# A change to a kernel

A Trainium2 kernel in raw Bass. Each change is traced through the code before it is run; then its result is given, and at the end why.

## The inputs

From the reference program:

~~~python
kernel_name = 'mk_vit_tower_cls_d1_tok_img512_r4_086c2f'
~~~

The reference program's inputs, by name, type and shape:

~~~text
x: float32 [64, 2, 104, 104]
cls_tok: float32 [1, 1, 128]
L0_tok_gamma: float32 [10, 104, 104]
L0_tok_beta: float32 [10, 104, 104]
L0_tok_W: float32 [128, 10, 8, 8]
L0_tok_b: float32 [128]
L0_attn_Wq: float32 [128, 128]
L0_attn_Wk: float32 [128, 128]
L0_attn_Wv: float32 [128, 128]
L0_attn_memory0: float32 [128, 128]
L0_ffn_W: float32 [7, 160, 160]
L0_ffn_b: float32 [7, 160]
~~~

## The kernel

This version passes the check below. Parts that the changes do not touch are left out, as marked.

~~~python
from contextlib import ExitStack
import concourse.bass as bass
from concourse import mybir
F32 = mybir.dt.float32
F32R = mybir.dt.float32r
ALU = mybir.AluOpType
ACT = mybir.ActivationFunctionType
AX = mybir.AxisListType
P = 128
B = 64
E = 128
S = 104
HALF = 4
N = S // (2 * HALF)
PATCHES = N * N
SHIFTS = 5
LR = 0.01
LN_EPS = 1e-5
TOK_EPS = 1e-7
PIXELS = 2 * SHIFTS * S * S
TILES = (PATCHES + 1) // 2
PER_GROUP = 4
GROUPS = (TILES + PER_GROUP - 1) // PER_GROUP
TOKENS = 2 * PER_GROUP
COLS = TOKENS * B
EARLY = 5
LEAD = 2
START = -LEAD * PER_GROUP
CONV_END = 71
ROW_SLOTS = 4
ROW = (N + N + 1) * B
RING = 2 * N
G_SLOTS = 10
VALUE_SLOTS = 8
STATE_SLOTS = 8
H_SLOTS = 5
H2_SLOTS = 6
OUT_SLOTS = 6
PRODUCTS = 3
TERM_ROWS = PRODUCTS * TOKENS * 2
STAT_CHUNKS = [(0, 16), (16, 16), (32, 20), (52, 16), (68, 16), (84, 12), (96, 8)]
STATS = [(0, 4, "mid", 3), (100, 4, "mid", 3), (0, 4, "edge", 2), (100, 4, "edge", 2),
         (4, 48, "edge", 3), (52, 44, "edge", 3), (96, 4, "edge", 3)] + [(4 * q, 4, "mid", 5) for q in range(1, 25)]
WQ, WK, WV, MEM, IDENT, SAME = range(6)
def tokens_of(g):
    return range(TOKENS * g, min(TOKENS * g + TOKENS, PATCHES))
def tiles_of(g):
    return range(PER_GROUP * g, min(PER_GROUP * g + PER_GROUP, TILES))
TOP, BOTTOM = 3, 1
LAST_ROW = N * (N - 1)
# ... lines 51 to 64 left out
def conv_items(g):
    return [(g, s, a, n) for s in range(SHIFTS) for a, n in pieces(g, s)]
LATE_ITEMS = [item for g in range(EARLY, GROUPS) for item in conv_items(g)]
LATE_COST = [n for _, _, _, n in LATE_ITEMS]
FIRST = (2, 2, 1, 1, 1, 1, 1, 1)
def late_item_step(i):
    if i < sum(FIRST):
        return START + next(k for k in range(len(FIRST)) if i < sum(FIRST[:k + 1]))
    return int(sum(LATE_COST[sum(FIRST):i]) / sum(LATE_COST[sum(FIRST):]) * CONV_END)
ITEM_STEPS = [late_item_step(i) for i in range(len(LATE_ITEMS))]
GROUP_STEP = {g: max(st for (gi, _, _, _), st in zip(LATE_ITEMS, ITEM_STEPS) if gi == g) for g in range(EARLY, GROUPS)}
def last_group_of_row(r):
    return (N * r + N - 1) // TOKENS
TAIL = PER_GROUP * (GROUPS - 4)
BACK = 4
def sum_step(t):
    return t - t % PER_GROUP + 1 + t % PER_GROUP // 2
def add_step(g):
    return PER_GROUP * g + 2 * PER_GROUP - 1
def affine_step(g):
    return add_step(g) + 1 + PER_GROUP
def finish_step(t):
    return affine_step(t // PER_GROUP) + 1 + t % PER_GROUP
LAST = GROUPS - 2
LAST_TILES = range(PER_GROUP * LAST, TILES)
EARLY_ROWS = 4
BY_SCALAR = ((2, 4), (3, 4), (4, 3), (4, 4))
ROW_4_TOKENS = {-7: (3, 0, 5), -6: (3, 5, 4), -4: (3, 9, 4), -3: (4, 0, 4), -2: (4, 4, 4), -1: (4, 8, 5)}
EARLY_TOKENS = TOKENS * EARLY
CORNER = 3 * N
def pool_scales(r, s):
    return SHIFTS * (r - 1) + s + 1 - len([at for at in BY_SCALAR if at <= (r, s)])
FIRST_SCALES = (-7, -5, -4, -3, -2)
def scale_step(r, s):
    if r == EARLY_ROWS:
        return FIRST_SCALES[s]
    g = last_group_of_row(r - 2)
    steps = [st for (gi, si, _, _), st in zip(LATE_ITEMS, ITEM_STEPS) if gi == g and si == s]
    return 1 + max(steps)
LATE_SCALES = [(r, s, scale_step(r, s)) for r in range(EARLY_ROWS, N) for s in range(SHIFTS)
               if (r, s) not in BY_SCALAR + ((N - 1, BOTTOM + 1),)]
def tower(nc, x_rows, x_windows, first_offsets, first_gamma, gamma, beta, weight, top_weight, last_row, smalls, bias, owners, cls_tok,
          out, parked):
    with ExitStack() as ctx:
        def sb(name, shape, dtype=F32):
            return ctx.enter_context(nc.sbuf_tensor(name, shape, dtype))
        def pb(name):
            return ctx.enter_context(nc.psum_tensor(name, [P, 512], F32))
        def sem(name):
            return ctx.enter_context(nc.semaphore(name))
# ... lines 115 to 164 left out
        last_var = sb("last_var", [P, PER_GROUP + 1])
# ... lines 166 to 175 left out
        conv_ps = [pb("conv0"), pb("conv1")]
        turn_ps = pb("turn")
        vr_ps = pb("vr_ps")
        first_ps = pb("first_ps")
        out_ps = pb("outs")
        dve_ps = pb("dve")
        second_ps = pb("second_ps")
# ... lines 183 to 241 left out
        g_ready = sem("g_ready")
# ... lines 243 to 253 left out
        vr_ready = sem("vr_ready")
        cls_state_done = sem("cls_state_done")
        first_done = sem("first_done")
        second_done = sem("second_done")
        state_ready = sem("state_ready")
        out_done = sem("out_done")
        h2_ready = sem("h2_ready")
        ln2_stats_ready = sem("ln2_stats_ready")
        ln2_mv_ready = sem("ln2_mv_ready")
# ... lines 263 to 266 left out
        last_three_ready = sem("last_three_ready")
        out_scaled = sem("out_scaled")
        pool_h2_ready = sem("pool_h2_ready")
        last_stored = sem("last_stored")
        def tile_no(t):
            return t + 2
        def states_to(t):
            return 1 + 2 * (t + 1)
        def gain_of(t):
            return ln2_gain[:, ln2_col(t):ln2_col(t) + 1]
        def shift_of(t):
            return ln2_shift[:, ln2_col(t):ln2_col(t) + 1]
        def out_bank(g):
            return {LAST - 1: turn_ps, LAST: conv_ps[0], LAST + 1: vr_ps}.get(g, out_ps)
        def turn_bank(g):
            return turn_ps if g <= LAST else conv_ps[0]
        def vr_bank(t):
            if t in (1, 3):
                return second_ps
            return conv_ps[1] if t >= TAIL + PER_GROUP and t % 2 == 0 else vr_ps
        def rho_of(t):
            return last_rstd[:, t - LAST_TILES[0]:t - LAST_TILES[0] + 1] if t in LAST_TILES else rstd[
                :, t // PER_GROUP, t % PER_GROUP:t % PER_GROUP + 1]
        def high_of(g):
            return last_high[:] if g > LAST else g_high[:, g % 2, 0:len(tiles_of(g)) * E]
        def low_of(g):
            return last_low[:] if g > LAST else g_low[:, g % 2, 0:len(tiles_of(g)) * E]
        def ln2_tiles(g):
            return LAST_TILES if g == LAST else tiles_of(g)
        def ln2_part(buf, g):
            return buf[:, g + BACK, PER_GROUP:PER_GROUP + len(ln2_tiles(g)) + (g == 0)]
        def banks_of(t):
            g = t // PER_GROUP
            if g == LAST - 1:
                return turn_ps, conv_ps[0]
            return (conv_ps[1], None) if g > LAST else (first_ps, second_ps)
        def ln2_col(t):
            return t if t < PER_GROUP else t + 1
        def ln2_cols(g):
            return ln2_col(ln2_tiles(g)[0]), ln2_col(ln2_tiles(g)[-1]) + (2 if g == 0 else 1)
        def last_cols(part):
            return (ln2_col(LAST_TILES[0]), ln2_col(LAST_TILES[3])) if part == 0 else (ln2_col(LAST_TILES[3]), ln2_col(TILES - 1) + 1)
        def last_part(buf, part):
            at = PER_GROUP + 3 * part
            return buf[:, LAST + BACK, at:at + 3 - part]
        def wait_scaled(eng, s, a, n):
            last = (a + n - 1) // N
            if a // N == 0:
                eng.wait_ge(scaled_first, s + 1)
            if a + n - 1 == CORNER:
                eng.wait_ge(corner_scaled, s + 1)
                last -= 1
            if (last, s) in BY_SCALAR:
                eng.wait_ge(scaled_by_scalar, BY_SCALAR.index((last, s)) + 1)
            elif last > 0:
                eng.wait_ge(scaled_rows, pool_scales(last, s))
        def wait_group(eng, g):
            if g < EARLY:
                eng.wait_ge(g_whole, g + 1)
            else:
                eng.wait_ge(g_ready, g + 1)
        def tile_of(buf, slots, t):
            at = (t % PER_GROUP) * E
            return buf[t // PER_GROUP % slots][:, at:at + E]
        def scale_shift(eng, r, s):
            offsets = (r if s < 3 else r - 1) % ROW_SLOTS
            right = N + (s - 1) % 2
            window = rows[:, r % ROW_SLOTS, 0:N] if s == 0 else rows[:, offsets, right:right + N]
            skip = 1 if r * N == CORNER else 0
            gains = gam_first[:, s] if r == 0 else gam[:, s, r * N + skip:r * N + N]
            if (r, s) == (N - 1, BOTTOM):
                gains = bottom[:, E:E + N]
            at = r % 2 * N
            return eng.tensor_tensor(scaled[:, s, at + skip:at + N], window[:, skip:N],
                                     gains.unsqueeze(2).to_broadcast([P, N - skip, B]), ALU.mult)
# ... lines 342 to 344 left out
            def load_row(r):
                if r >= ROW_SLOTS:
                    sp.wait_ge(scaled_rows, pool_scales(r - 3, SHIFTS - 1))
                    sp.wait_ge(scaled_by_scalar, len([at for at in BY_SCALAR if at[0] <= r - 3]))
                    if r - 3 >= CORNER // N:
                        sp.wait_ge(corner_scaled, SHIFTS)
                sp.dma_start(rows[:, r % ROW_SLOTS], x_windows[:, r]).then_inc(row_in[r % ROW_SLOTS], 16)
            def load_images(i):
                row, count = STAT_CHUNKS[i]
                sp.dma_start(images[:, row:row + count], x_rows[:, row:row + count]).then_inc(images_in[i], 16)
            def store(g):
                sp.wait_ge(result_ready, g + 1)
                count = len(tiles_of(g))
                block_of = result[g % OUT_SLOTS].rearrange("p (k e) -> p k e", e=E)
                for half in range(2):
                    sp.dma_start(out[:, bass.ds(1 + TOKENS * g + half, count, 2)],
                                 block_of[half * B:half * B + B, 0:count]).then_inc(stored[g % OUT_SLOTS], 16)
# ... lines 362 to 415 left out
        def _(pe):
            def conv(item):
                g, s, a, n = item
                if s == 0 and a == tokens_of(g)[0] and g >= 2:
                    pe.wait_ge(g_ready, g - 1)
                wait_scaled(pe, s, a, n)
                at, first = (a - tokens_of(g)[0]) * B, s == 0 and a == tokens_of(g)[0]
# ... lines 423 to 438 left out
            def conv_shifts(g, a, z):
                for item in conv_items(g):
                    if a <= item[1] < z:
                        conv(item)
            def late_conv(t, half):
                share = [i for i, st in enumerate(ITEM_STEPS) if st == t]
                mid = (len(share) + 1) // 2
                for i in share[:mid] if half == 0 else share[mid:]:
                    conv(LATE_ITEMS[i])
            def early(g):
                if g > 0:
                    pe.wait_ge(g_whole, g)
                    pe.wait_ge(h_ready, g)
                pe.matmul(turn_ps[:, 0:COLS], terms[:, g], own_scales[:], start=True, stop=True).then_inc(early_terms, 1)
            def turn(g):
                wait_group(pe, g)
                if 0 < g <= LAST:
                    pe.wait_ge(h_ready, g)
                for i in range(len(tiles_of(g))):
                    last = pe.transpose(turn_bank(g)[:, i * E:i * E + E], g_t[:, g % G_SLOTS, i * E:i * E + E],
                                        small[:, IDENT])
                last.then_inc(turned, 1)
            def vr(t):
                g, at = t // PER_GROUP, (t % PER_GROUP) * E
                pe.wait_ge(low_ready, g + 1)
                pe.wait_ge(vr_ready, tile_no(t) - (2 if t >= TAIL + PER_GROUP or 0 < t < PER_GROUP else 1))
                for i, (x, w) in enumerate(((low_of(g), w_high), (high_of(g), w_low), (high_of(g), w_high))):
                    last = pe.matmul(vr_bank(t)[:, 0:2 * E], x[:, at:at + E], w[:], start=(i == 0), stop=(i == 2))
                last.then_inc(vr_done, 1)
            def products(g):
                tiles = tiles_of(g)
                pe.wait_ge(vr_ready, tile_no(tiles[-1]))
                for t in tiles:
                    at, slot = (t % PER_GROUP) * E, t % VALUE_SLOTS
                    first_bank, second_bank = banks_of(t)
                    first = pe.matmul(first_bank[:, at:at + E], values[0:B, slot, 0], values[0:B, slot, 1], start=True,
                                      stop=True, skip_group_check=True)
                    if t < TILES - 1:
                        second = pe.matmul(second_bank[:, at:at + E], values[B:P, slot, 0], values[B:P, slot, 1], start=True,
                                           stop=True, skip_group_check=True)
                first.then_inc(first_done, len(tiles))
                if tiles[-1] < TILES - 1:
                    second.then_inc(second_done, len(tiles))
            def reads(g):
                tiles = tiles_of(g)
                for t in tiles:
                    at = (t % PER_GROUP) * E
                    pe.wait_ge(state_ready, min(states_to(t), states_to(TILES - 1) - 1))
                    for half in range(2 if t < TILES - 1 else 1):
                        a = half * B
                        last = pe.matmul(out_bank(g)[a:a + B, at:at + E], g_t[:, g % G_SLOTS, at + a:at + a + B],
                                         state[:, t % STATE_SLOTS, half], start=True, stop=True, skip_group_check=True)
                last.then_inc(out_done, len(tiles))
            def step(t):
                g, i = t // PER_GROUP, t % PER_GROUP
                if t == START:
                    late_conv(t, 0)
                if i == 0 and g + LEAD < GROUPS:
                    turn(g + LEAD)
                if t > START:
                    late_conv(t, 0)
                if t + PER_GROUP >= 0:
                    vr(t + PER_GROUP)
                if t == TAIL - 1:
                    turn(LAST)
                if i == 1 and g + LEAD + 1 < EARLY:
                    early(g + LEAD + 1)
                late_conv(t, 1)
                if i == 0 and g >= 0:
                    if g > 0:
                        pe.wait_ge(state_ready, states_to(t - 1))
                    products(g)
                    if g > 0:
                        pe.wait_ge(h2_ready, tile_no(t - PER_GROUP - 1))
                        reads(g - 1)
            def tail():
                g = TAIL // PER_GROUP
                pe.wait_ge(state_ready, states_to(TAIL - 1))
                products(g)
                turn(LAST + 1)
                vr(TAIL + 4)
                vr(TAIL + 5)
                pe.wait_ge(h2_ready, tile_no(TAIL - PER_GROUP - 1))
                reads(g - 1)
                vr(TAIL + 6)
                vr(TAIL + 7)
                pe.wait_ge(h_ready, GROUPS)
                products(g + 1)
                vr(TAIL + 8)
                vr(TAIL + 9)
                pe.wait_ge(out_scaled, PER_GROUP)
                reads(g)
                vr(TAIL + 10)
                vr(TAIL + 11)
                pe.wait_ge(state_ready, states_to(TAIL + 3))
                products(LAST)
                vr(TAIL + 12)
                products(LAST + 1)
                pe.wait_ge(state_ready, states_to(TAIL + 7))
                reads(g + 1)
                reads(LAST)
                reads(LAST + 1)
            pe.wait_ge(weight_in, 16)
            conv_shifts(0, 0, SHIFTS)
            pe.wait_ge(small_in, 16)
            pe.wait_ge(gamma_in, 16)
            pe.wait_ge(beta_in, 16)
            pe.wait_ge(ones_ready, 1)
            pe.wait_ge(owners_in, 32)
            for blk, ps in enumerate((turn_ps, second_ps)):
                count = P if blk == 0 else PATCHES - P
                for kind, table in enumerate((bet, gam)):
# ... lines 551 to 558 left out
            pe.wait_ge(centered, 3)
            pe.matmul(out_ps[:, 0:E], wk_c[:], wq_c[:], start=True, stop=True, skip_group_check=True)
            pe.matmul(out_ps[:, E:2 * E], center[:], small[:, WV], start=True, stop=True,
                      skip_group_check=True).then_inc(products_done, 1)
            pe.matmul(first_ps[:, 0:E], wq_c[:], small[:, MEM], start=True, stop=False, skip_group_check=True)
            conv_shifts(1, 0, SHIFTS)
            pe.wait_ge(cls_t_ready, 1)
            pe.wait_ge(w_vr_ready, 2)
            pe.matmul(vr_ps[:, 0:2 * E], cls_t[:], w_vr[:], start=True, stop=True).then_inc(vr_done, 1)
            pe.wait_ge(table_low_ready, 2)
            pe.wait_ge(picks_ready, 2)
# ... lines 570 to 595 left out
            conv_shifts(EARLY - 1, 4, SHIFTS)
            pe.wait_ge(state_ready, 1)
            pe.matmul(out_ps[:, 0:E], cls_t[:], state[:, STATE_SLOTS - 1, 1], start=True,
                      stop=True).then_inc(out_done, 1)
# ... lines 600 to 603 left out
        def _(act):
            def group_out(g):
                cols = len(tokens_of(g)) * B
                if g < EARLY:
                    act.wait_ge(conv_step, SHIFTS * (g + 1))
                else:
                    act.wait_ge(group_done, g - EARLY + 1)
                if g >= G_SLOTS:
                    act.wait_ge(out_done, tile_no(tiles_of(g - G_SLOTS)[-1]))
                act.copy(g_t[:, g % G_SLOTS, 0:cols], conv_ps[g % 2][:, 0:cols]).then_inc(g_ready, 1)
            def scale_token(t, s):
                r, j = t // N, t % N
                window = rows[:, r % ROW_SLOTS, j] if s == 0 else rows[
                    :, (r if s < 3 else r - 1) % ROW_SLOTS, N + (s - 1) % 2 + j]
                return act.activation(scaled[:, s, t % RING], window, ACT.Identity, scale=gam[:, s, t:t + 1])
            def scale_here(r, s):
                for j in range(1 if r * N == CORNER else 0, N):
                    last = scale_part(r, s, j)
                last.then_inc(scaled_by_scalar, 1)
            def scale_part(r, s, j):
                act.wait_ge(row_in[r % ROW_SLOTS], 16 * (r // ROW_SLOTS + 1))
                act.wait_ge(gamma_in, 16)
                act.wait_ge(conv_step, SHIFTS * last_group_of_row(r - 2) + s + 1)
                return scale_token(r * N + j, s)
            def high(g):
                wait_group(act, g)
                if 2 <= g <= LAST:
                    act.wait_ge(vr_done, tile_no(tiles_of(g - 2)[-1]))
                act.copy(high_of(g), g_t[:, g % G_SLOTS, 0:len(tiles_of(g)) * E]).then_inc(high_ready, 1)
            def rows_out(g):
                act.wait_ge(turned, g + 1)
                if g >= H_SLOTS:
                    act.wait_ge(h2_ready, tile_no(tiles_of(g - H_SLOTS)[-1]))
                cols = len(tiles_of(g)) * E
                act.activation(h[g % H_SLOTS][:, 0:cols], turn_bank(g)[:, 0:cols], ACT.Identity,
                               scale=moments[:, 4:5]).then_inc(h_ready, 1)
            def values_out(t):
                act.wait_ge(vr_done, tile_no(t))
                act.wait_ge(rho_ready, min(t // PER_GROUP, LAST) + 2)
                act.activation(values[:, t % VALUE_SLOTS].rearrange("p a e -> p (a e)"), vr_bank(t)[:, 0:2 * E], ACT.Identity,
                               scale=rho_of(t)).then_inc(vr_ready, 1)
            def finish(t):
                g = t // PER_GROUP
                act.wait_ge(ln2_affine_ready, LAST + 2 if t in LAST_TILES[3:] else min(g, LAST) + 1)
                if t == tiles_of(g)[0] and g >= OUT_SLOTS:
                    act.wait_ge(stored[g % OUT_SLOTS], 32 * (g // OUT_SLOTS))
                return act.activation(tile_of(result, OUT_SLOTS, t), tile_of(h2, H2_SLOTS, t), ACT.Identity,
                                      scale=gain_of(t), bias=shift_of(t))
            def finish_next(t):
                last = finish(t)
                if t % PER_GROUP == PER_GROUP - 1:
                    last.then_inc(result_ready, 1)
            def out_copy(t):
                g, at = t // PER_GROUP, (t % PER_GROUP) * E
                act.wait_ge(out_done, tile_no(tiles_of(g)[-1]))
                act.activation(tile_of(h2, H2_SLOTS, t), out_bank(g)[:, at:at + E], ACT.Identity,
                               scale=rho_of(t)).then_inc(out_scaled, 1)
            def finish_cls():
                act.wait_ge(ln2_affine_ready, 1)
                act.activation(cls_result[:], cls_h2[:], ACT.Identity, scale=ln2_gain[:, PER_GROUP:PER_GROUP + 1],
                               bias=ln2_shift[:, PER_GROUP:PER_GROUP + 1])
            def step(t):
                g, i = t // PER_GROUP, t % PER_GROUP
                if i == 0 and g + LEAD < GROUPS:
                    high(g + LEAD)
                if t < 0 and i == 0:
                    rows_out(g + LEAD)
                if t + PER_GROUP >= 0:
                    values_out(t + PER_GROUP)
                if t >= 0 and i == 0 and g + LEAD < GROUPS:
                    rows_out(g + LEAD)
                if t in ROW_4_TOKENS:
                    s, first, count = ROW_4_TOKENS[t]
# ... lines 677 to 680 left out
                if t == finish_step(0):
                    finish_cls()
                for k in range(TILES):
                    if finish_step(k) == t < TAIL - 2:
                        finish_next(k)
                for done, st in GROUP_STEP.items():
                    if st == t:
                        group_out(done)
            def tail():
                rows_out(LAST)
                values_out(TAIL + 4)
                high(LAST)
                values_out(TAIL + 5)
                rows_out(LAST + 1)
                values_out(TAIL + 6)
                values_out(TAIL + 7)
                for t in range(TAIL - PER_GROUP, TAIL):
                    out_copy(t)
                high(LAST + 1)
                for t in range(TAIL - 15, TAIL - 12):
                    finish_next(t)
                for t in LAST_TILES[0:4]:
                    values_out(t)
                for t in range(TAIL, TAIL + 4):
                    out_copy(t)
                values_out(LAST_TILES[4])
                for t in range(TAIL - 12, TAIL - 8):
                    finish_next(t)
                for t in range(TAIL - 8, TAIL - 6):
                    finish_next(t)
                for t in range(TAIL + 4, TAIL + 8):
                    out_copy(t)
                for t in range(TAIL - 6, LAST_TILES[0]):
                    finish_next(t)
                act.wait_ge(stored[LAST % OUT_SLOTS], 32 * (LAST // OUT_SLOTS))
                finish(LAST_TILES[0])
                finish(LAST_TILES[1])
                finish(LAST_TILES[4]).then_inc(result_ready, 2)
                act.wait_ge(result_ready, LAST + 2)
                act.wait_ge(last_three_ready, 1)
                act.dma_start(out[:, bass.ds(2 + TOKENS * LAST, PER_GROUP, 2)],
                              result[LAST % OUT_SLOTS].rearrange("p (k e) -> p k e", e=E)[B:P]).then_inc(last_stored, 16)
            act.dma_start(cls_col[:], cls_tok.rearrange("(e o) -> e o", o=1)).then_inc(cls_in, 16)
            act.dma_start(cls_h[B:P], cls_tok.partition_broadcast(B)).then_inc(cls_in, 16)
            act.wait_ge(owners_zero, 1)
            act.dma_start(own[0:TERM_ROWS], owners).then_inc(owners_in, 16)
            act.dma_start(bias_row[0:1], bias.unsqueeze(0)).then_inc(owners_in, 16)
            act.wait_ge(zeros_ready, 1)
            act.copy(terms[:], zeros[:].unsqueeze(1).to_broadcast([P, GROUPS, E])).then_inc(terms_zero, 1)
            act.wait_ge(cls_in, 32)
            act.wait_ge(cls_padded, 1)
# ... lines 732 to 739 left out
            group_out(0)
            for blk, ps in enumerate((turn_ps, second_ps)):
                count = P if blk == 0 else PATCHES - P
                act.wait_ge(tables_done, blk + 1)
                act.copy(term_parts[0:count, blk, :, 0],
                         ps[0:count, 0:2 * E].rearrange("p (k e) -> p k e", e=E)).then_inc(table_high_ready, 1)
            act.wait_ge(products_done, 1)
            act.copy(w_vr[:, 0:E], out_ps[:, 0:E]).then_inc(w_vr_ready, 1)
            act.mul(w_vr[:, E:2 * E], out_ps[:, E:2 * E], LR).then_inc(w_vr_ready, 1)
            act.wait_ge(w_vr_ready, 2)
            act.copy(w_high[:], w_vr[:]).then_inc(w_high_ready, 1)
# ... lines 751 to 760 left out
            act.copy(terms[0:TERM_ROWS, 0:PER_GROUP], turn_ps[0:TERM_ROWS].rearrange("p (g e) -> p g e", e=E))
            act.copy(terms[0:TERM_ROWS, PER_GROUP], second_ps[0:TERM_ROWS, 0:E]).then_inc(early_rows_ready, 1)
            scale_here(2, 4)
            group_out(2)
            act.wait_ge(cls_state_done, 1)
            act.copy(state[:, STATE_SLOTS - 1, 1], first_ps[:, 0:E]).then_inc(state_ready, 1)
            act.wait_ge(row_in[CORNER // N], 16)
            for s in range(SHIFTS):
# ... lines 769 to 780 left out
        def _(dve):
            def whole(g):
                dve.wait_ge(early_terms, g + 1)
                dve.wait_ge(g_ready, g + 1)
                dve.tensor_tensor(g_t[:, g % G_SLOTS], turn_ps[:, 0:COLS], g_t[:, g % G_SLOTS],
                                  ALU.add).then_inc(g_whole, 1)
            def ln1_stats_of(t):
                g = t // PER_GROUP
                dve.wait_ge(h_ready, g + 1)
                op = dve.bn_stats(ln1_stats[:, t + 1], tile_of(h, H_SLOTS, t))
                if t == tiles_of(g)[-1]:
                    op.then_inc(ln1_stats_ready, 1)
            def first_state(t):
                dve.wait_ge(first_done, t + 1)
                if t >= STATE_SLOTS:
                    dve.wait_ge(out_done, tile_no(t - STATE_SLOTS))
                dve.wait_ge(state_ready, states_to(t - 1))
                at = (t % PER_GROUP) * E
                dve.tensor_tensor(state[:, t % STATE_SLOTS, 0], banks_of(t)[0][:, at:at + E], state[:, (t - 1) % STATE_SLOTS, 1],
                                  ALU.add).then_inc(state_ready, 1)
            def second_state(t):
                dve.wait_ge(second_done, t + 1)
                dve.wait_ge(state_ready, states_to(t) - 1)
                at = (t % PER_GROUP) * E
                dve.tensor_tensor(state[:, t % STATE_SLOTS, 1], banks_of(t)[1][:, at:at + E], state[:, t % STATE_SLOTS, 0],
                                  ALU.add).then_inc(state_ready, 1)
            def ln1_moments(tiles):
                dve.wait_ge(ln1_stats_ready, tiles[-1] // PER_GROUP + 2)
                for t in tiles:
                    last = dve.bn_aggr(ln1_mv[:, t + 1], ln1_stats[:, t + 1])
                last.then_inc(ln1_mv_ready, 1)
            def ln1_variance(tiles, to):
                a, z = tiles[0] + 1, tiles[-1] + 2
                dve.wait_ge(ln1_mv_ready, min(tiles[0] // PER_GROUP, LAST) + 2)
                dve.tensor_scalar(to, ln1_mv[:, a:z, 1], powers[:, 10:11], moments[:, 3:4], ALU.add,
                                  ALU.mult).then_inc(ln1_var_ready, 1)
            def add_out(t):
                g, at, a = t // PER_GROUP, (t % PER_GROUP) * E, P if t < TILES - 1 else B
                bank = out_bank(g)
                dve.wait_ge(out_done, tile_no(tiles_of(g)[-1]))
                if t % PER_GROUP == 0 and g >= H2_SLOTS:
                    dve.wait_ge(result_ready, g - H2_SLOTS + 1)
                dve.scalar_tensor_tensor(tile_of(h2, H2_SLOTS, t)[0:a], bank[0:a, at:at + E], rho_of(t)[0:a],
                                         tile_of(h, H_SLOTS, t)[0:a], ALU.mult, ALU.add).then_inc(h2_ready, 1)
            def ln2_stats_of(t):
                if TAIL - PER_GROUP <= t < LAST_TILES[0]:
                    dve.wait_ge(pool_h2_ready, t // PER_GROUP - TAIL // PER_GROUP + 2)
                else:
                    dve.wait_ge(h2_ready, tile_no(t if t < TAIL else t - 3 * PER_GROUP))
                dve.bn_stats(ln2_stats[:, ln2_col(t)], tile_of(h2, H2_SLOTS, t)).then_inc(ln2_stats_ready, 1)
            def finish_here(t):
                return dve.tensor_scalar(tile_of(result, OUT_SLOTS, t), tile_of(h2, H2_SLOTS, t), gain_of(t), shift_of(t),
                                         ALU.mult, ALU.add)
            def add_cls():
                dve.wait_ge(out_done, 1)
                dve.scalar_tensor_tensor(cls_h2[B:P], out_ps[B:P, 0:E], cls_rho[B:P], cls_h[B:P], ALU.mult,
                                         ALU.add).then_inc(h2_ready, 1)
            def cls_stats():
                dve.wait_ge(h2_ready, 1)
                dve.bn_stats(ln2_stats[:, PER_GROUP], cls_h2[:]).then_inc(ln2_stats_ready, 1)
            def group_stats(g):
                for t in tiles_of(g):
                    ln2_stats_of(t)
            def ln2_moments(g, part=0):
                a, z = ln2_cols(g) if g < LAST else last_cols(part)
                dve.wait_ge(ln2_stats_ready, z)
                for c in range(a, z):
                    last = dve.bn_aggr(ln2_mv[:, c], ln2_stats[:, c])
                last.then_inc(ln2_mv_ready, 1)
            def ln2_variance(g, part=0):
                a, z = ln2_cols(g) if g < LAST else last_cols(part)
                dve.wait_ge(ln2_mv_ready, g + 1 + part)
                to = ln2_part(var, g) if g < LAST else last_part(var, part)
                dve.tensor_scalar(to, ln2_mv[:, a:z, 1], LN_EPS, None, ALU.add).then_inc(ln2_var_ready, 1)
            def ln2_affine(g, part=0):
                a, z = ln2_cols(g) if g < LAST else last_cols(part)
                roots = ln2_part(rstd, g) if g < LAST else last_part(rstd, part)
                if g < LAST - BACK:
                    dve.wait_ge(rho_ready, g + BACK + 2)
                else:
                    dve.wait_ge(ln2_rstd_ready, g - (LAST - BACK) + 1 + part)
                dve.scalar_tensor_tensor(ln2_gain[:, a:z], unit[:, 0:z - a], 1.0, roots, ALU.mult, ALU.add)
                dve.scalar_tensor_tensor(ln2_shift[:, a:z], ln2_mv[:, a:z, 0], -1.0, roots, ALU.mult,
                                         ALU.mult).then_inc(ln2_affine_ready, 1)
            def step(t):
# ... lines 866 to 877 left out
                for k in fresh:
                    ln1_stats_of(k)
                if t == -3:
                    add_cls()
                if t == -2:
                    cls_stats()
                for k in range(GROUPS):
                    if add_step(k) == t - 1:
                        group_stats(k)
                for k in range(GROUPS):
                    if add_step(k) == t:
                        for m in tiles_of(k):
                            add_out(m)
                for k in range(GROUPS):
                    if add_step(k) == t - 1:
                        ln2_moments(k)
                        ln2_variance(k)
                if i == 2 and ahead < GROUPS:
                    ln1_moments(tiles_of(ahead))
                    ln1_variance(tiles_of(ahead), var[:, ahead, 0:PER_GROUP])
                if i == 2 and ahead + 1 < EARLY:
                    whole(ahead + 1)
                for k in range(GROUPS):
                    if affine_step(k) == t:
                        ln2_affine(k)
            def tail():
                g = TAIL // PER_GROUP
                group_stats(g - 2)
                ln2_moments(g - 2)
                ln2_variance(g - 2)
                ln2_affine(g - 3)
                first_state(TAIL)
                ln1_stats_of(LAST_TILES[0])
                second_state(TAIL)
                ln1_stats_of(LAST_TILES[1])
                first_state(TAIL + 1)
                ln1_stats_of(LAST_TILES[2])
                second_state(TAIL + 1)
                ln1_stats_of(LAST_TILES[3])
                first_state(TAIL + 2)
                ln1_stats_of(LAST_TILES[4])
                second_state(TAIL + 2)
                ln1_moments(LAST_TILES)
                first_state(TAIL + 3)
                ln1_variance(LAST_TILES, last_var[:])
                second_state(TAIL + 3)
                ln2_affine(g - 2)
                first_state(TAIL + 4)
                second_state(TAIL + 4)
                first_state(TAIL + 5)
                second_state(TAIL + 5)
                ln2_stats_of(TAIL - 4)
                first_state(TAIL + 6)
                ln2_stats_of(TAIL - 3)
                second_state(TAIL + 6)
                ln2_stats_of(TAIL - 2)
                first_state(TAIL + 7)
                ln2_stats_of(TAIL - 1)
                second_state(TAIL + 7)
                ln2_moments(g - 1)
                ln2_variance(g - 1)
                first_state(LAST_TILES[0])
                second_state(LAST_TILES[0])
                ln2_stats_of(TAIL)
                first_state(LAST_TILES[1])
                ln2_stats_of(TAIL + 1)
                second_state(LAST_TILES[1])
                ln2_stats_of(TAIL + 2)
                first_state(LAST_TILES[2])
                ln2_stats_of(TAIL + 3)
                second_state(LAST_TILES[2])
                ln2_affine(g - 1)
                first_state(LAST_TILES[3])
                ln2_moments(g)
                second_state(LAST_TILES[3])
                ln2_variance(g)
                first_state(LAST_TILES[4])
                group_stats(g + 1)
                ln2_moments(g + 1)
                ln2_variance(g + 1)
                for t in LAST_TILES[0:3]:
                    add_out(t)
                for t in LAST_TILES[0:3]:
                    ln2_stats_of(t)
                ln2_moments(LAST, 0)
                ln2_variance(LAST, 0)
                for t in LAST_TILES[3:]:
                    add_out(t)
                for t in LAST_TILES[3:]:
                    ln2_stats_of(t)
                ln2_moments(LAST, 1)
                ln2_variance(LAST, 1)
                ln2_affine(g)
                ln2_affine(g + 1)
                ln2_affine(LAST, 0)
                dve.wait_ge(ln2_affine_ready, LAST + 1)
                dve.wait_ge(stored[LAST % OUT_SLOTS], 32 * (LAST // OUT_SLOTS))
                finish_here(LAST_TILES[2])
                ln2_affine(LAST, 1)
                dve.wait_ge(ln2_affine_ready, LAST + 2)
                finish_here(LAST_TILES[3]).then_inc(last_three_ready, 1)
            dve.memset(zeros[:], 0.0).then_inc(zeros_ready, 1)
            dve.memset(cls_t[:], 0.0).then_inc(cls_padded, 1)
            dve.memset(cls_h[0:B], 0.0)
            dve.memset(cls_h2[0:B], 0.0)
            dve.memset(scale_cols[:], 0.0).then_inc(scale_cols_zero, 1)
# ... lines 984 to 1007 left out
            dve.wait_ge(weight_means_ready, 2)
            dve.tensor_scalar(w_minus[:], w_mv[:, :, 0], -1.0, None, ALU.mult).then_inc(weight_means_ready, 1)
            dve.wait_ge(cls_in, 32)
            dve.bn_stats(ln1_stats[:, 0], cls_h[:]).then_inc(ln1_stats_ready, 1)
            dve.wait_ge(ln1_stats_ready, 1)
            dve.bn_aggr(ln1_mv[:, 0], ln1_stats[:, 0]).then_inc(ln1_mv_ready, 1)
            dve.wait_ge(ln1_mv_ready, 1)
            dve.tensor_scalar(cls_var[:], ln1_mv[:, 0, 1:2], LN_EPS, None, ALU.add).then_inc(ln1_var_ready, 1)
            dve.wait_ge(picks_ready, 1)
            for kind in range(2):
# ... lines 1018 to 1055 left out
            dve.wait_ge(image_sums_done, 1)
            dve.tensor_scalar(moments[:, 0:1], both[:, 0:1], 1.0 / PIXELS ** 2, None, ALU.mult).then_inc(stats_step, 1)
            dve.tensor_scalar(moments[:, 6:7], both[:, 0:1], -1.0 / PIXELS, None, ALU.mult).then_inc(stats_step, 1)
            dve.wait_ge(stats_step, 5)
            dve.tensor_scalar(moments[:, 2:3], both[:, 0:1], moments[:, 0:1], TOK_EPS, ALU.mult,
# ... lines 1061 to 1080 left out
        def _(pool):
            def scale(r, s):
                if s == 0:
                    pool.wait_ge(row_in[r % ROW_SLOTS], 16 * (r // ROW_SLOTS + 1))
                if r >= 2:
                    pool.wait_ge(conv_step, SHIFTS * last_group_of_row(r - 2) + s + 1)
                if (r, s) == (N - 1, BOTTOM):
                    pool.wait_ge(bottom_in, 16)
                scale_shift(pool, r, s).then_inc(scaled_rows, 2 if (r, s) == (N - 1, BOTTOM) else 1)
            def low(g):
                pool.wait_ge(high_ready, g + 1)
                pool.tensor_tensor(low_of(g), g_t[:, g % G_SLOTS, 0:len(tiles_of(g)) * E], high_of(g),
                                   ALU.subtract).then_inc(low_ready, 1)
            def power(g):
                back, cols = g - BACK, PER_GROUP
                pool.wait_ge(ln1_var_ready, g + 2)
                if back >= 0:
                    pool.wait_ge(ln2_var_ready, back + 1)
                    cols = 2 * PER_GROUP + (back == 0)
                pool.tensor_tensor(rstd[:, g, 0:cols], var[:, g, 0:cols], powers[:, 0:cols], ALU.pow).then_inc(rho_ready, 1)
            def add_outs(g):
                pool.wait_ge(out_scaled, tiles_of(g)[-1] - TAIL + PER_GROUP + 1)
                pool.tensor_tensor(h2[g % H2_SLOTS], h2[g % H2_SLOTS], h[g % H_SLOTS], ALU.add).then_inc(pool_h2_ready, 1)
            def ln2_power(g):
                pool.wait_ge(ln2_var_ready, g + 1)
                pool.tensor_tensor(ln2_part(rstd, g), ln2_part(var, g), powers[:, 0:PER_GROUP],
                                   ALU.pow).then_inc(ln2_rstd_ready, 1)
            def last_power(part):
                pool.wait_ge(ln2_var_ready, LAST + 1 + part)
                pool.tensor_tensor(last_part(rstd, part), last_part(var, part), powers[:, 0:3 - part],
                                   ALU.pow).then_inc(ln2_rstd_ready, 1)
            def step(t):
                g, i = t // PER_GROUP, t % PER_GROUP
                if i == 0 and g + LEAD < GROUPS:
                    low(g + LEAD)
                if i == 3 and g + LEAD < GROUPS:
                    power(g + LEAD)
                for r, s, st in LATE_SCALES:
                    if st == t:
                        scale(r, s)
            def tail():
                ln2_power(LAST - 4)
                low(LAST)
                pool.wait_ge(ln1_var_ready, LAST + 2)
                pool.tensor_tensor(last_rstd[:], last_var[:], powers[:, 0:PER_GROUP + 1], ALU.pow).then_inc(rho_ready, 1)
                low(LAST + 1)
                add_outs(TAIL // PER_GROUP - 1)
                ln2_power(LAST - 3)
                add_outs(TAIL // PER_GROUP)
                ln2_power(LAST - 2)
                add_outs(TAIL // PER_GROUP + 1)
                ln2_power(LAST - 1)
                last_power(0)
                last_power(1)
            pool.memset(powers[:, 0:9], -0.5)
            pool.memset(powers[:, 9:10], 0.5).then_inc(consts_ready, 1)
            for a, z in ((0, 2), (2, 4), (4, 5), (5, 6), (6, 7), (7, len(STATS))):
                _, n_rows, cols, w = STATS[a]
                count = n_rows * (S - 2 * HALF if cols == "mid" else 2 * HALF)
                pool.memset(stat_w[:, 0, 2 * a:2 * z], float(w * count // 2))
                last = pool.memset(stat_w[:, 1, 2 * a:2 * z], float(w))
            last.then_inc(consts_ready, 1)
            pool.wait_ge(gamma_in, 16)
            for r in range(1, EARLY_ROWS):
                for s in range(SHIFTS):
                    if r == 2 and s == 0:
                        pool.wait_ge(consts_ready, 2)
                        pool.wait_ge(ln1_var_ready, 1)
                        pool.tensor_tensor(cls_rho[:], cls_var[:], powers[:, 0:1], ALU.pow).then_inc(rho_ready, 1)
                    if r == EARLY_ROWS - 1 and s == 1:
                        pool.wait_ge(image_var_ready, 1)
                        pool.tensor_tensor(moments[:, 4:6], moments[:, 3:4].to_broadcast([P, 2]), powers[:, 8:10],
                                           ALU.pow).then_inc(image_power_ready, 1)
                    if (r, s) not in BY_SCALAR:
# ... lines 1155 to 1158 left out
def kernel(x, cls_tok, L0_tok_gamma, L0_tok_beta, L0_tok_W, L0_tok_b, L0_attn_Wq, L0_attn_Wk, L0_attn_Wv,
# ... lines 1160 to 1163 left out
    def windows(a):
        m = a.shape[0]
        a = a.reshape(m, 2, N, 2, HALF, N, 2, HALF)
        return a.transpose(3, 6, 1, 4, 7, 0, 2, 5).reshape(P, m, N, N)
# ... lines 1168 to 1189 left out
    arrays = {
# ... lines 1191 to 1201 left out
        "owners": np.tile(np.repeat(np.eye(TOKENS, dtype=np.float32), 2, axis=0), (PRODUCTS, 1)),
# ... lines 1203 to 1206 left out
    for name, a in arrays.items():
        in_map[name] = np.ascontiguousarray(a)
        args.append(nc.dram_tensor(name, in_map[name].shape, F32, kind="ExternalInput").ap())
    args.append(nc.dram_tensor("out", (B, PATCHES + 1, E), F32, kind="ExternalOutput").ap())
    args.append(nc.dram_tensor("parked", (PATCHES, 2, 2, E), F32, kind="Internal").ap())
# ... lines 1212 to 1214 left out
~~~

## The check

Each version is built for the chip and then run in the instruction-level simulator with its race detector on. The run must end, and the outputs must be finite and agree with the reference within bounds. A version can fail by a data race, a semaphore race, a deadlock, NaN or inf, wrong values, a read of memory that it has not written, or a refusal by the build. The simulator fills memory that was never written with NaN and refuses most reads of bytes that still belong to an earlier tile.

## Change 1, to the kernel above

~~~diff
--- before.py
+++ after.py
@@ -277,12 +277,14 @@
         def shift_of(t):
             return ln2_shift[:, ln2_col(t):ln2_col(t) + 1]
         def out_bank(g):
-            return {LAST - 1: turn_ps, LAST: conv_ps[0], LAST + 1: vr_ps}.get(g, out_ps)
+            return {LAST - 1: turn_ps, LAST: conv_ps[0], LAST + 1: first_ps}.get(g, out_ps)
         def turn_bank(g):
             return turn_ps if g <= LAST else conv_ps[0]
         def vr_bank(t):
             if t in (1, 3):
                 return second_ps
+            if t in LAST_TILES[2:]:
+                return second_ps if t % 2 else first_ps
             return conv_ps[1] if t >= TAIL + PER_GROUP and t % 2 == 0 else vr_ps
         def rho_of(t):
             return last_rstd[:, t - LAST_TILES[0]:t - LAST_TILES[0] + 1] if t in LAST_TILES else rstd[
@@ -299,7 +301,9 @@
             g = t // PER_GROUP
             if g == LAST - 1:
                 return turn_ps, conv_ps[0]
-            return (conv_ps[1], None) if g > LAST else (first_ps, second_ps)
+            if g == LAST:
+                return conv_ps[1], vr_ps
+            return (second_ps, None) if g > LAST else (first_ps, second_ps)
         def ln2_col(t):
             return t if t < PER_GROUP else t + 1
         def ln2_cols(g):
@@ -513,29 +517,30 @@
                         reads(g - 1)
             def tail():
                 g = TAIL // PER_GROUP
+                pe.wait_ge(g_ready, GROUPS)
+                vr(TAIL + 4)
                 pe.wait_ge(state_ready, states_to(TAIL - 1))
                 products(g)
                 turn(LAST + 1)
-                vr(TAIL + 4)
                 vr(TAIL + 5)
+                vr(TAIL + 6)
                 pe.wait_ge(h2_ready, tile_no(TAIL - PER_GROUP - 1))
                 reads(g - 1)
-                vr(TAIL + 6)
                 vr(TAIL + 7)
                 pe.wait_ge(h_ready, GROUPS)
                 products(g + 1)
                 vr(TAIL + 8)
                 vr(TAIL + 9)
-                pe.wait_ge(out_scaled, PER_GROUP)
-                reads(g)
+                pe.wait_ge(state_ready, states_to(TAIL + 3))
                 vr(TAIL + 10)
                 vr(TAIL + 11)
-                pe.wait_ge(state_ready, states_to(TAIL + 3))
+                pe.wait_ge(h2_ready, tile_no(TAIL - 1))
+                reads(g)
                 products(LAST)
+                pe.wait_ge(state_ready, states_to(TAIL + 7))
+                reads(g + 1)
                 vr(TAIL + 12)
                 products(LAST + 1)
-                pe.wait_ge(state_ready, states_to(TAIL + 7))
-                reads(g + 1)
                 reads(LAST)
                 reads(LAST + 1)
             pe.wait_ge(weight_in, 16)
@@ -690,27 +695,24 @@
                 rows_out(LAST)
                 values_out(TAIL + 4)
                 high(LAST)
+                rows_out(LAST + 1)
                 values_out(TAIL + 5)
-                rows_out(LAST + 1)
                 values_out(TAIL + 6)
+                high(LAST + 1)
                 values_out(TAIL + 7)
-                for t in range(TAIL - PER_GROUP, TAIL):
-                    out_copy(t)
-                high(LAST + 1)
                 for t in range(TAIL - 15, TAIL - 12):
                     finish_next(t)
                 for t in LAST_TILES[0:4]:
                     values_out(t)
+                finish_next(TAIL - 12)
                 for t in range(TAIL, TAIL + 4):
                     out_copy(t)
-                values_out(LAST_TILES[4])
-                for t in range(TAIL - 12, TAIL - 8):
-                    finish_next(t)
-                for t in range(TAIL - 8, TAIL - 6):
+                for t in range(TAIL - 11, TAIL - 8):
                     finish_next(t)
                 for t in range(TAIL + 4, TAIL + 8):
                     out_copy(t)
-                for t in range(TAIL - 6, LAST_TILES[0]):
+                values_out(LAST_TILES[4])
+                for t in range(TAIL - 8, LAST_TILES[0]):
                     finish_next(t)
                 act.wait_ge(stored[LAST % OUT_SLOTS], 32 * (LAST // OUT_SLOTS))
                 finish(LAST_TILES[0])
@@ -823,10 +825,10 @@
                 dve.scalar_tensor_tensor(tile_of(h2, H2_SLOTS, t)[0:a], bank[0:a, at:at + E], rho_of(t)[0:a],
                                          tile_of(h, H_SLOTS, t)[0:a], ALU.mult, ALU.add).then_inc(h2_ready, 1)
             def ln2_stats_of(t):
-                if TAIL - PER_GROUP <= t < LAST_TILES[0]:
-                    dve.wait_ge(pool_h2_ready, t // PER_GROUP - TAIL // PER_GROUP + 2)
+                if TAIL <= t < LAST_TILES[0]:
+                    dve.wait_ge(pool_h2_ready, t // PER_GROUP - TAIL // PER_GROUP + 1)
                 else:
-                    dve.wait_ge(h2_ready, tile_no(t if t < TAIL else t - 3 * PER_GROUP))
+                    dve.wait_ge(h2_ready, tile_no(t if t < TAIL else t - 2 * PER_GROUP))
                 dve.bn_stats(ln2_stats[:, ln2_col(t)], tile_of(h2, H2_SLOTS, t)).then_inc(ln2_stats_ready, 1)
             def finish_here(t):
                 return dve.tensor_scalar(tile_of(result, OUT_SLOTS, t), tile_of(h2, H2_SLOTS, t), gain_of(t), shift_of(t),
@@ -906,47 +908,49 @@
                 ln2_moments(g - 2)
                 ln2_variance(g - 2)
                 ln2_affine(g - 3)
+                ln1_stats_of(LAST_TILES[0])
+                ln1_stats_of(LAST_TILES[1])
+                ln1_stats_of(LAST_TILES[2])
+                ln1_stats_of(LAST_TILES[3])
                 first_state(TAIL)
-                ln1_stats_of(LAST_TILES[0])
                 second_state(TAIL)
-                ln1_stats_of(LAST_TILES[1])
                 first_state(TAIL + 1)
-                ln1_stats_of(LAST_TILES[2])
+                ln1_stats_of(LAST_TILES[4])
                 second_state(TAIL + 1)
-                ln1_stats_of(LAST_TILES[3])
+                ln1_moments(LAST_TILES)
                 first_state(TAIL + 2)
-                ln1_stats_of(LAST_TILES[4])
+                ln1_variance(LAST_TILES, last_var[:])
                 second_state(TAIL + 2)
-                ln1_moments(LAST_TILES)
                 first_state(TAIL + 3)
-                ln1_variance(LAST_TILES, last_var[:])
                 second_state(TAIL + 3)
                 ln2_affine(g - 2)
+                for t in range(TAIL - 4, TAIL):
+                    add_out(t)
                 first_state(TAIL + 4)
+                ln2_stats_of(TAIL - 4)
                 second_state(TAIL + 4)
+                ln2_stats_of(TAIL - 3)
                 first_state(TAIL + 5)
+                ln2_stats_of(TAIL - 2)
                 second_state(TAIL + 5)
-                ln2_stats_of(TAIL - 4)
+                ln2_stats_of(TAIL - 1)
                 first_state(TAIL + 6)
-                ln2_stats_of(TAIL - 3)
+                ln2_moments(g - 1)
                 second_state(TAIL + 6)
-                ln2_stats_of(TAIL - 2)
+                ln2_variance(g - 1)
                 first_state(TAIL + 7)
-                ln2_stats_of(TAIL - 1)
                 second_state(TAIL + 7)
-                ln2_moments(g - 1)
-                ln2_variance(g - 1)
                 first_state(LAST_TILES[0])
                 second_state(LAST_TILES[0])
+                ln2_affine(g - 1)
+                first_state(LAST_TILES[1])
                 ln2_stats_of(TAIL)
-                first_state(LAST_TILES[1])
+                second_state(LAST_TILES[1])
                 ln2_stats_of(TAIL + 1)
-                second_state(LAST_TILES[1])
+                first_state(LAST_TILES[2])
                 ln2_stats_of(TAIL + 2)
-                first_state(LAST_TILES[2])
+                second_state(LAST_TILES[2])
                 ln2_stats_of(TAIL + 3)
-                second_state(LAST_TILES[2])
-                ln2_affine(g - 1)
                 first_state(LAST_TILES[3])
                 ln2_moments(g)
                 second_state(LAST_TILES[3])
@@ -957,18 +961,18 @@
                 ln2_variance(g + 1)
                 for t in LAST_TILES[0:3]:
                     add_out(t)
+                ln2_affine(g)
                 for t in LAST_TILES[0:3]:
                     ln2_stats_of(t)
                 ln2_moments(LAST, 0)
                 ln2_variance(LAST, 0)
                 for t in LAST_TILES[3:]:
                     add_out(t)
+                ln2_affine(g + 1)
                 for t in LAST_TILES[3:]:
                     ln2_stats_of(t)
                 ln2_moments(LAST, 1)
                 ln2_variance(LAST, 1)
-                ln2_affine(g)
-                ln2_affine(g + 1)
                 ln2_affine(LAST, 0)
                 dve.wait_ge(ln2_affine_ready, LAST + 1)
                 dve.wait_ge(stored[LAST % OUT_SLOTS], 32 * (LAST // OUT_SLOTS))
@@ -1099,7 +1103,7 @@
                     cols = 2 * PER_GROUP + (back == 0)
                 pool.tensor_tensor(rstd[:, g, 0:cols], var[:, g, 0:cols], powers[:, 0:cols], ALU.pow).then_inc(rho_ready, 1)
             def add_outs(g):
-                pool.wait_ge(out_scaled, tiles_of(g)[-1] - TAIL + PER_GROUP + 1)
+                pool.wait_ge(out_scaled, tiles_of(g)[-1] - TAIL + 1)
                 pool.tensor_tensor(h2[g % H2_SLOTS], h2[g % H2_SLOTS], h[g % H_SLOTS], ALU.add).then_inc(pool_h2_ready, 1)
             def ln2_power(g):
                 pool.wait_ge(ln2_var_ready, g + 1)
@@ -1124,11 +1128,10 @@
                 pool.wait_ge(ln1_var_ready, LAST + 2)
                 pool.tensor_tensor(last_rstd[:], last_var[:], powers[:, 0:PER_GROUP + 1], ALU.pow).then_inc(rho_ready, 1)
                 low(LAST + 1)
-                add_outs(TAIL // PER_GROUP - 1)
                 ln2_power(LAST - 3)
                 add_outs(TAIL // PER_GROUP)
+                add_outs(TAIL // PER_GROUP + 1)
                 ln2_power(LAST - 2)
-                add_outs(TAIL // PER_GROUP + 1)
                 ln2_power(LAST - 1)
                 last_power(0)
                 last_power(1)
~~~

### Trace

1. Hunks in order.
- `out_bank`: group 21 moves from `vr_ps` to `first_ps`.
- `vr_bank`: tiles 82 and 84 go to `first_ps`, tile 83 to `second_ps`.
- `banks_of`: group 20 uses `conv_ps[1], vr_ps`; group 21 uses `second_ps`.
- PE tail: `g_ready` wait added, `vr(76)` moved forward, the `out_scaled` wait replaced by `h2_ready`, `reads` and `products` reordered.
- ACT tail: `rows_out(21)` and `high(21)` earlier; `out_copy` of tiles 68..71 dropped; finishes reordered.
- `ln2_stats_of`: new `pool_h2_ready` and `h2_ready` thresholds.
- DVE tail: `ln1_stats_of` earlier, `add_out(68..71)` added, stats and affines shifted.
- Pool: `add_outs` threshold lowered; `add_outs(17)` removed; order with `ln2_power(18)` changed.

2. Numbers: N=13, PATCHES=169, TILES=85, GROUPS=22, LAST=20, TAIL=72, tail `g`=18, `LAST_TILES` 80..84. `vr_bank` gives 76, 78, 80 conv1; 77, 79, 81 vr_ps; 82 first; 83 second; 84 first. Products: 18 first/second, 19 turn/conv0, 20 conv1/vr_ps, 21 second. Reads: 17 and 18 out_ps, 19 turn_ps, 20 conv0, 21 first_ps.

3. conv1. `vr(76)` overwrites the bank of conv group 21. `pe.wait_ge(g_ready, GROUPS)` needs all 22 `group_out` copies; GROUP_STEP is at most 71, so ACT issues them before its tail. `vr(78)` waits `vr_ready` 78, so `values_out(76)` is done; `vr(80)` waits 80, so 78 is done. `products(20)` waits `tile_no(83)`=85, so 80 is done. Conv1 is consumed before each rewrite.

4. vr_ps. `vr(77)` waits 77 (tile 75 copied), `vr(79)` waits 79 (77), `vr(81)` waits 81 (79). `products(20)` at 85 covers tile 81. Nothing writes it afterwards, since reads(21) has moved away.

5. first_ps and second_ps. Could `vr(82)` overwrite products of group 18 before DVE adds them? `pe.wait_ge(state_ready, states_to(TAIL + 3))` is 1+2*76=153, which includes `second_state(75)`. It stands before `vr(82)`'s neighbours 82 and 83 in program order. `vr(84)` waits `vr_ready` 84, so `values_out(82)` has read first_ps. `products(21)` waits 86: tile 83 has left second_ps and tile 84 has left first_ps. `reads(21)` follows it on PE. The Trainium skill's PSUM page makes the bank × quadrant the unit of conflict, and these waits cover whole banks.

6. turn_ps, conv0, out_ps. `products(19)` follows `h_ready` 22, so rows_out(20) and rows_out(21) have read turn_ps and conv0. `reads(19)` and `reads(20)` follow `state_ready` 161, after `second_state(79)`. For out_ps, `reads(17)` waits `h2_ready` 69 (`add_out(67)`). `reads(18)` waits `tile_no(71)`=73, and `add_out(71)` is the 73rd increment (cls, then 72 tiles). That replaces the dropped `out_scaled` wait with the new reader.

7. Accumulation flags. Every vr group starts with `start=(i == 0)` and its three matmuls are adjacent, so no other start cuts into a partial sum. Products and reads are single start/stop matmuls with disjoint columns. Earlier setup of first_ps is partly left out, but groups 0..18 already reuse that bank with start.

8. Value and state slots. Values 76..79 take slots 4..7, last read by `products(17)`; `vr(76)` follows it on PE even though `products(18)` now comes later. Matmuls complete in program order, so `vr_done` covers the reads. Values 80..83 take slots 0..3 after products(18); value 84 takes slot 4 after products(19). `first_state(76)` waits out_done 70 (reads(17) gives 73), `first_state(80)` waits 74 (reads(18) gives 77), `first_state(84)` waits 78 (reads(19) gives 81). Each of those reads precedes the products it would otherwise wait behind.

9. New `add_out(68..71)` on DVE: reads out_ps, h slot 2 and `rstd[:, 17]`, writes h2 slot 5. Waits are `out_done` 73 and `result_ready` 12, meaning group 11, the previous holder of slot 5, is finished. The rstd value is ordered through rho_ready → values → vr_ready → products → out_done. h was ordered by DVE's own `h_ready` 22 wait. Only one tensor operand is in PSUM, so the operand rule holds.

10. Counts. `out_scaled` now reaches 4 after tile 75 and 8 after 79; `add_outs(18)` waits 75-72+1=4 and `add_outs(19)` waits 8. `pool_h2_ready` is 1 and 2, matching `18-18+1` and `19-18+1`. For tile 80, `tile_no(72)`=74, which is 73 plus add_out(80); tile 84 waits `tile_no(76)`=78, the fifth. Tile 68 falls in the else branch and waits 70. `ln2_moments(17)` waits 73 and `ln2_moments(18)` 77, one per stats in order. All agree.

11. Deadlock, first half. DVE waits h_ready 21 for tiles 80..83; rows_out(20) needs `turned` 21 from PE step 71 and h2_ready 65. Tile 84 waits h_ready 22: rows_out(21) needs turn(21), which follows products(18) needing only state 145. On ACT, values 76 and high(20) stand before it; vr(76) is earlier on PE and vr_done 77 is met. `ln1_moments` waits 23 stats, delivered. Pool then does ln2_power(16), low(20), last_rstd, low(21); high(21) is before values 79. So rho_ready 22 and values 80..83 follow. No cycle found there.

12. Deadlock, second half. PE `reads(18)` needs add_out(71), which DVE issues before `first_state(76)` and whose own wait is for reads(17). ACT issues values 80..83 before `out_copy(72)`, so `products(20)` cannot wait behind ACT's out_copy. ACT's `out_copy(76)` waits reads(19), issued before `vr(84)`; values 84 follows it. `ln2_affine(17)` needs ln2_power(17), which stands before both add_outs on Pool. `ln2_stats_of(72)` needs add_outs(18), fed by out_copy 72..75. `ln2_affine(18)` needs ln2_power(18), after add_outs(19), whose out_scaled 8 was already needed by group_stats(19).

13. End. `add_out(80)` needs out_done 85 and state 169, reached by second_state(83); `add_out(84)` needs result_ready 16, supplied by finish 61..63 after finish_next(60) with affine count 16. `last_power(0)` waits ln2_var_ready 21, in order. The affine counter runs 18, 19, 20, 21, 22, so the finish thresholds still name the right columns. Finishes on ACT keep ascending tile order, so result_ready still counts groups.

14. Weighing: no fault was met. The riskiest new access is `vr(82)` and `vr(83)` into first_ps and second_ps while group 18's products may be live; `pe.wait_ge(state_ready, states_to(TAIL + 3))` closes it. The second is reads(18) into out_ps, closed by h2_ready 73. The left-out parts of `step` and SP leave little doubt. A pass is the forecast.

Verdict before the run: it passes the check (chance of passing: 88 in 100).

### Result

The version passed the check.

## Why change 1 passed

A near version failed with a data race:

~~~text
PsumBankConflict: PSUM bank conflict (core 0): PE WRITE(conv1) and the earlier Activation READ(conv1) both use PSUM bank 1, partitions 0-31, and nothing orders them: the earlier instruction is Activation instruction #272 and engine PE is only synchronized with Activation instructions through #271.
Prior Instruction I-2601 : ACT TensorCopy wait:S[out_done]>=49 out=[dt.float32@g_t_set+512:[[5120, 128], [1, 64]]] in=[dt.float32@conv1_set:[[512, 128], [1, 64]]]  update:S[g_ready]++1
[cut]
~~~

From that version to this one (the hunks that bear on the fault; 4 others are left out):

~~~diff
--- before.py
+++ after.py
@@ -518,4 +518,5 @@
             def tail():
                 g = TAIL // PER_GROUP
+                pe.wait_ge(g_ready, GROUPS)
                 vr(TAIL + 4)
                 pe.wait_ge(state_ready, states_to(TAIL - 1))
~~~

The weak place is moving `vr(TAIL + 4)` to the front of PE's tail. `vr_bank(76)` is `conv_ps[1]`, the bank that conv group 21 fills (21 % 2 = 1) and `group_out(21)` copies out on ACT. `vr(76)`'s own waits do not reach that copy: `vr_ready` 78 - 2 = 76 proves only `values_out(74)`.

The near version lacks `pe.wait_ge(g_ready, GROUPS)`. Its message fits `group_out(21)`: 64 columns of conv1 (one token), `g_t_set+512` (slot 1), `out_done` 49 = `tile_no(47)`, update `g_ready`. PE is synchronized only through ACT #271; the copy is #272. The PE write is likely the first matmul of `vr(76)`; the message names only its bank.

In the starting kernel `vr(76)` followed `products(18)`, which waits `vr_ready` 77 (`values_out(75)`), and `turn(21)`, whose `wait_group` waits `g_ready` 22. The move lost both; the new line restores the order, since only `group_out` is printed as incrementing `g_ready`, once for each of 22 groups.

The rule, from the message and the Trainium skill's PSUM page: two engines on one bank and quadrant must be ordered. The near version on a chip is not run.

The trace in hindsight. The forecast was right. Step 3 decided it, quoting the wait that the near version lacks; step 14 ranked `vr(82)` as riskier.
Step 7 is false in "Products and reads are single start/stop matmuls with disjoint columns": the two halves of one tile in `reads` share columns `at:at + E`, on partitions 0..63 and 64..127.
Step 11 is false in "products(18) needing only state 145": it also waits `vr_ready` 77, met by `values_out(75)`.
Step 3's place for `group_out` before ACT's tail rests on the left-out driver loop. The pass settles step 14's doubt about left-out `step` and SP lines for the simulator.

To carry over. When a matmul into a reused PSUM bank is moved earlier in its queue, list the waits it formerly stood behind and check that one still covers the last read of that bank by another engine.
